# A change to a kernel

A Trainium2 kernel in raw Bass for eight cores. Each change is traced through the code before it is run; then its result is given, and at the end why.

## The inputs

From the reference program:

~~~python
kernel_name = 'mk_conv_preact_d1_conv_nchw384_be76ce'
_drawn_inputs = setup_inputs
def setup_inputs(seed: int = 0):
    np.random.seed(seed)
    _w = jnp.asarray
    def _rec_inputs():
        import jax
        import jax.numpy as jnp
        _gk = jax.random.key(seed)
        x = -4.65e-05 + 0.9999 * jax.random.normal(jax.random.fold_in(_gk, 1), (2, 384, 256, 256), jnp.float32)
        return x
    x = _rec_inputs()
    def _L0_conv_setup():
        import jax, jax.numpy as jnp
        import numpy as np
        B, DIM, H, W = (2, 384, 256, 256)
        HID = DIM * 1
        P = 8
        key = jax.random.key(seed)
        k0, k1, k2, k3, k4 = jax.random.split(key, 5)
        x = jax.random.normal(k0, (B, DIM, H, W), jnp.float32)
        fft_filter = jax.random.normal(k1, (HID, P, P // 2 + 1), jnp.float32)
        w_in = jax.random.normal(k2, (HID, DIM), jnp.float32) * (1.0 / np.sqrt(DIM))
        w_dw = jax.random.normal(k3, (HID, 1, 3, 3), jnp.float32) * (1.0 / 3.0)
        w_out = jax.random.normal(k4, (DIM, HID // 2), jnp.float32) * (1.0 / np.sqrt(HID // 2))
        return {'x': x, 'fft_filter': fft_filter, 'w_in': w_in, 'w_dw': w_dw, 'w_out': w_out}
    _L0_conv_all = _L0_conv_setup()
    _L0_conv_in = {k: v for k, v in _L0_conv_all.items() if k in ('fft_filter', 'w_in', 'w_dw', 'w_out', )}
    del _L0_conv_all
    return {
        "x": x,
        "L0_conv_fft_filter": _L0_conv_in["fft_filter"],
        "L0_conv_w_in": _L0_conv_in["w_in"],
        "L0_conv_w_dw": _L0_conv_in["w_dw"],
        "L0_conv_w_out": _L0_conv_in["w_out"],
    }
def setup_inputs(seed=0):
    import zlib
    import numpy as np
    out = dict(_drawn_inputs(seed))
    spreads = {}
    factors = {}
    for name, (base, spread) in spreads.items():
        noise = np.random.default_rng([zlib.crc32(name.encode()), seed]).standard_normal(out[name].shape)
        drawn = base * np.exp(spread * noise) if base else spread * noise
        out[name] = jnp.asarray(drawn.astype(out[name].dtype))
    for name, factor in factors.items():
        out[name] = (out[name] * factor).astype(out[name].dtype)
    return out
~~~

## The kernel

This version passes the check below. Parts that the changes do not touch are left out, as marked.

~~~python
from contextlib import ExitStack
import concourse.bass as bass
from concourse import mybir
F32 = mybir.dt.float32
F32R = mybir.dt.float32r
ALU = mybir.AluOpType
ACT = mybir.ActivationFunctionType
P = 128
EDGE = 8
NB, CH, H, W = 2, 384, 256, 256
CORES = 8
SIDE = H // 2
KT = CH // P
GROUPS = 32
CPG = CH // GROUPS
EPS = 1e-5
SR = 2 * EDGE
OWN = SIDE // SR
STRIPS = OWN + 1
TW = SIDE + 2
NPAIR = 4
PARTS = SIDE // (NPAIR * EDGE)
GROUPS_X = OWN * PARTS + 2
PC = NPAIR * EDGE
MOST = NPAIR + 1
UNIT = 2
XRING = 6
STRIP_PAIRS = PARTS * NPAIR + 1
PAIRS = OWN * STRIP_PAIRS + 2 * NPAIR + 1
UNITS = -(-PAIRS // UNIT)
# ... lines 31 to 48 stand in the diff
    first = g // PARTS * STRIP_PAIRS + g % PARTS * NPAIR
    return range(first, first + NPAIR + has_more(g)) if g < GROUPS_X else range(0)
def part_of(n):
    S, q = n // STRIP_PAIRS, n % STRIP_PAIRS
    p = min(q // NPAIR, (1 if S == OWN else PARTS - 1))
    return S * PARTS + p, q - p * NPAIR
FIRST_COLS = 3 * PC // 2
WINDOWS = ([(0, 1, SR - 1, 0, FIRST_COLS), (0, 1, SR - 1, FIRST_COLS, SIDE - FIRST_COLS)]
           + [(S, 0, SR, 0, SIDE) for S in range(1, OWN - 1)]
           + [(OWN - 1, 0, SR // 2, 0, SIDE), (OWN - 1, SR // 2, SR // 2, 0, SIDE), (OWN, 0, 1, 0, SIDE)])
# ... lines 59 to 96 left out
def bank_jobs(S, p):
# ... lines 98 to 101 left out
    few = len(pairs_of(g + 1)) < NPAIR
# ... lines 103 to 109 left out
def tensor_share(S, p, i):
    work, until = 0, 0
    for v in range(PARTS):
        pairs = pairs_of(S * PARTS + v + 1)
# ... lines 114 to 123 left out
    use, n = {}, 0
    for S in range(NW + 1):
# ... lines 126 to 142 left out
def dma_before(w):
    return sum(v < w for v in DMA_WINDOWS)
# ... lines 145 to 149 left out
    if tile == 1 and w in TENSOR_WINDOWS:
        return 0
    return (9 if tile == vector_first(w) else 8) - len(dma_taps(tile, w))
def centers_before(tile, w):
# ... lines 154 to 175 stand in the diff
        wi_lo = sb("wi_lo", [P, KT, CH], F32R)
        wo1_hi = sb("wo1_hi", [P, CH], F32R)
        wo1_lo = sb("wo1_lo", [P, CH], F32R)
        wo2_hi = sb("wo2_hi", [P, CH], F32R)
        wo2_lo = sb("wo2_lo", [P, CH], F32R)
        minus_one = sb("minus_one", [P, P], F32R)
        fil = sb("fil", [P, CH])
        dft_s = sb("dft_s", [P, P])
        dftt_s = sb("dftt_s", [P, P])
        taps = sb("taps", [P, KT, 10])
        beta = sb("beta", [P, KT])
# ... lines 187 to 205 stand in the diff
        gs = sem("gs")
        gp = sem("gp")
        ga = sem("ga")
        filter_made = sem("filter_made")
        fil_ready = sem("fil_ready")
        wi_split = sem("wi_split")
        wo_split = sem("wo_split")
        diag_ready = sem("diag_ready")
# ... lines 214 to 216 left out
        xt_in = [sem(f"xt_in{r}") for r in range(XRING)]
        b_done = sem("b_done")
        bx_ready = sem("bx_ready")
        rest_done = sem("rest_done")
        lo_ready = sem("lo_ready")
        a_done = sem("a_done")
# ... lines 223 to 240 left out
        stored = [sem(f"stored{m}") for m in range(KT)]
        late_res_in = [sem(f"late_res_in{m}") for m in range(KT)]
        late_x_in = sem("late_x_in")
        late_stored = sem("late_stored")
# ... lines 245 to 250 stand in the diff
            strip, r0, nr, c0, cols = WINDOWS[w]
            dst = acc[:, k, r0:r0 + nr, c0:c0 + cols]
            centers, by_dmas, others = [], [], []
            for di in (-1, 0, 1):
                for dj in (-1, 0, 1):
                    if k == 1 and w in TENSOR_WINDOWS:
                        continue
                    op = (dst, t_buf[:, strip % 2, k, r0 + 1 + di:r0 + 1 + di + nr, c0 + 1 + dj:c0 + 1 + dj + cols],
                          taps[:, k, (di + 1) * 3 + dj + 1:(di + 1) * 3 + dj + 2])
# ... lines 260 to 264 left out
        def tmp_of(w, k, i):
            return tmp[:, SUM_IN[k] if i == 0 else 1 - SUM_IN[k], area(w)[0]]
        def gelu2(w):
            rows, cols = area(w)
# ... lines 269 to 274 left out
        def y_of(w, m):
            if w == NW - 1:
                return y_last[:, m:m + 1]
            rows, cols = area(w)
            if w == NW - 2:
                return tmp[:, m // 2, SR // 2 * (m % 2):SR // 2 * (m % 2 + 1)]
            return y[:, m, rows, cols]
        def own(x, w, m):
            first, cols = win_strip(w) * SR - 1 + win_first(w), area(w)[1]
            return x[m, :, first:first + win_rows(w), cols]
        def bank(use):
            return ps[:, F_BANKS + M_BANKS + use % O_BANKS]
        def dft_bank(n):
            return ps[:, n % F_BANKS, 0:CH]
        def mix_bank(n):
            return ps[:, F_BANKS + n % M_BANKS, 0:CH]
        def t_bank(S, p, k):
            cols = PC if S < OWN else 2 * PC
            rows = SR if S < OWN else 1
            return bank(USE["t", S, p, k])[:, 0:rows * cols].rearrange("p (r c) -> p r c", c=cols)
# ... lines 295 to 309 stand in the diff
                if u >= XRING:
                    sp.wait_ge(b_done, (u - XRING + 1) * UNIT)
                pairs = min(UNIT, PAIRS - u * UNIT)
                sp.dma_start(xt[:, u % XRING, 0:pairs].rearrange("p q c -> p (q c)"), x_px[u, :, 0:pairs * CH]
                             ).then_inc(xt_in[u % XRING], 16)
            def store(w, m):
                if not 0 <= w < NW:
                    return
                if w >= NW - 2:
                    sp.wait_ge(emptied, USE["y", w, m, len(chunks(w)) - 1] + 1)
                elif w == NW - 3:
                    sp.wait_ge(late_res_in[m], 16)
                else:
                    sp.wait_ge(res_in[m], (w + 1) * 16)
                sp.dma_start(own(out, w, m), y_of(w, m)).then_inc(stored[m] if w < NW - 3 else late_stored, 16)
            def load_late_x():
                sp.wait_ge(gelu_ready, (NW - 3) * 2)
                sp.wait_ge(b_done, PAIRS)
                for w in (NW - 2, NW - 1):
# ... lines 329 to 349 stand in the diff
                    while u < UNITS and pairs and (u - XRING + 1) * UNIT <= pairs[-1] + 1 + AHEAD:
                        load(u)
                        u += 1
                    if p < 2:
# ... lines 354 to 360 left out
            for m in range(KT):
                sp.wait_ge(stored[m], (NW - 3) * 16)
            sp.wait_ge(late_stored, 3 * KT * 16)
        @block.gpsimd
        def _(pool):
            nc.gpsimd.memset(wo2_lo[0:P - LO].bitcast(F32), 0.0).then_inc(wo2_padded, 1)
            pool.wait_ge(stat_ready, KT)
# ... lines 368 to 377 left out
            def fence():
                fences[0] += 1
                pool.wait_ge(pool_step, fences[0])
                nc.gpsimd.tensor_tensor(pool_s[:, 1:2], pool_s[:, 0:1], pool_s[:, 0:1], ALU.add).then_inc(pool_step, 1)
            def add_pair(w, k):
# ... lines 383 to 386 left out
                pool.dma_start(tmp_of(w, k, 0), tmp_of(w, k, 1), accum_op=ALU.add).then_inc(pair_in[k], 16)
            def add_taps(w, k):
# ... lines 389 to 393 left out
                pool.dma_start(acc[:, k, *area(w)], tmp_of(w, k, 0), accum_op=ALU.add).then_inc(tap_in[k], 16)
# ... lines 395 to 403 left out
        def _(pe):
            pe.wait_ge(set_in, 176)
            nc.tensor.matmul(ps[:, 7, 0:CH], sel_s, filt_s, start=True, stop=True).then_inc(filter_made, 1)
# ... lines 407 to 410 left out
            def mean_share(bank):
                pe.wait_ge(gs, 13)
                for k in range(KT):
                    for c in range(KT):
                        mm = nc.tensor.matmul(ps[:, bank, k:k + 1], wi[:, c, k * P:(k + 1) * P], gst[:, 11:12],
                                              start=(c == 0), stop=(c == KT - 1))
                mm.then_inc(gp, 1)
            def forward(n):
                if n >= PAIRS:
                    return
                u, q = divmod(n, UNIT)
                if q == 0:
                    pe.wait_ge(xt_in[u % XRING], (u // XRING + 1) * 16)
                wait(pe, lo_ready, n - F_BANKS + 1)
                for k in range(KT):
                    mm = nc.tensor.matmul(dft_bank(n)[:, k * P:(k + 1) * P],
                                          xt[:, u % XRING, q, k * P:(k + 1) * P], dft_s[:],
                                          start=(k == 0), stop=(k == KT - 1))
                mm.then_inc(b_done, 1)
            def rest(n):
                if n >= PAIRS or n in LOW_BY_VECTOR:
                    return
# ... lines 433 to 446 stand in the diff
                    nc.tensor.matmul(mix_bank(n), hi, wi_lo[:, k], start=False, stop=False)
# ... lines 448 to 456 stand in the diff
                pairs = pairs_of(g)
                if k == 0:
                    pe.wait_ge(tf_ready, pairs[-1] + 1)
                    if g == 0:
                        pe.wait_ge(beta_ready, 1)
                        pe.wait_ge(fil_ready, 1)
                use = USE["t", S, p, k]
                wait(pe, emptied, use - O_BANKS + 1)
                for q in range(NPAIR):
                    o = t_bank(S, p, k)
                    if S == OWN:
                        o = o[:, 0, q * 2 * EDGE:(q + 1) * 2 * EDGE].rearrange("p (a c) -> p a c", a=2)
                        px = by_patch[:, :, 0]
                    else:
                        o = o[:, :, q * EDGE:(q + 1) * EDGE]
                        px = dftt_s[:]
                    mm = nc.tensor.matmul(o, tf[:, pairs[q] % TFRING, k * P:(k + 1) * P], px,
                                          start=True, stop=True)
                mm.then_inc(d_done, 1)
            def inverse_right(S):
                use = USE["right", S]
                pairs = pairs_of(min((S + 1) * PARTS, GROUPS_X) - 1)
                wait(pe, emptied, use - O_BANKS + 1)
# ... lines 480 to 486 left out
            def outward(w, m, n):
# ... lines 488 to 491 left out
                wait(pe, emptied, use - O_BANKS + 1)
# ... lines 493 to 498 left out
                nc.tensor.matmul(o, wo1_lo[:, mw], g1_hi[:, r0:r1, cols], start=False, stop=False)
                nc.tensor.matmul(o, wo1_hi[:, mw], g1_lo[:, r0:r1, cols], start=False, stop=False)
                nc.tensor.matmul(o, wo2_hi[:, mw], g2[:, r0:r1, cols], start=False, stop=False)
                nc.tensor.matmul(o, wo2_lo[:, mw], g2[:, r0:r1, cols],
# ... lines 503 to 505 left out
            def sum_taps(w):
# ... lines 507 to 509 left out
                for n, (r0, r1) in enumerate(chunks(w)):
                    use = USE["taps", w, n]
                    wait(pe, emptied, use - O_BANKS + 1)
                    o = bank(use).rearrange("p (r c) -> p r c", c=SIDE)
                    for tap in range(9):
                        di, dj = tap // 3, tap % 3
                        mm = nc.tensor.matmul(o, tap_diag(tap),
# ... lines 517 to 526 stand in the diff
                through_mixing(n)
            mean_share(6)
            pe.wait_ge(wo_split, 4)
            pe.wait_ge(wo2_padded, 1)
            for S in range(NW + 1):
                for p in range(PARTS):
                    pairs = pairs_of(S * PARTS + p + 1)
                    for i, jobs in enumerate(bank_jobs(S, p)):
                        if i < len(pairs):
                            through_mixing(pairs[i])
# ... lines 537 to 539 left out
                        sum_taps(SUMMED_AFTER[S, p])
        @block.scalar
        def _(act):
            def evacuate_forward(n):
# ... lines 544 to 558 stand in the diff
                    act.wait_ge(tap[k], taps_before(k, w + 1))
                    if k == 2:
                        act.wait_ge(g_ready, w * 2 + 1)
            def evacuate_inverse(S, p, k):
                done = KT * (S * PARTS + p) + S
                rows, cols = (1, 2 * PC) if S == OWN else (SR, PC)
# ... lines 565 to 567 left out
                nc.scalar.activation(t_buf[:, S % 2, k, 2:2 + rows, 1 + p * cols:1 + (p + 1) * cols],
                                     t_bank(S, p, k), ACT.Identity, bias=beta[:, k:k + 1]).then_inc(emptied, 1)
            def evacuate_right(S):
                act.wait_ge(d_done, KT * min((S + 1) * PARTS, GROUPS_X) + S + 1)
                rows = 1 if S == OWN else SR
                for k in range(KT):
                    last = nc.scalar.activation(t_buf[:, S % 2, k, 2:2 + rows, TW - 1],
                                                bank(USE["right", S])[:, k * SR:k * SR + rows],
                                                ACT.Identity, bias=beta[:, k:k + 1])
                last.then_inc(emptied, 1)
            def evacuate_out(w, m, n):
                if w >= NW - 2:
                    return
# ... lines 581 to 586 stand in the diff
                nc.scalar.activation(dst, bank(USE["y", w, m, n])[:, 0:(r1 - r0) * c
                                                                  ].rearrange("p (r c) -> p r c", c=c),
                                     ACT.Identity).then_inc(emptied, 1)
            def evacuate(name, *which):
                {"t": evacuate_inverse, "right": evacuate_right, "y": evacuate_out}[name](*which)
            def halo(S, k):
# ... lines 593 to 596 left out
                nc.scalar.activation(t_buf[:, S % 2, k, 0:2], t_buf[:, (S - 1) % 2, k, SR:SR + 2],
                                     ACT.Identity).then_inc(halo_ready, 1)
            def make_diag():
                act.wait_ge(b_done, PAIRS)
                for n in range(9):
                    nc.scalar.activation(tap_diag(n), minus_one[:].bitcast(F32), ACT.Copy,
                                         scale=taps[:, 1, n:n + 1]).then_inc(diag_made, 1)
            def evacuate_taps(w, n):
# ... lines 605 to 608 left out
                nc.scalar.activation(acc[:, 1, r0:r1], bank(USE["taps", w, n]).rearrange("p (r c) -> p r c", c=SIDE),
                                     ACT.Copy, scale=-1.0).then_inc(emptied, 1)
            def center(w, k, h):
                if not 0 <= w < NW:
                    return
                if h == 0:
# ... lines 615 to 620 stand in the diff
                    ins = nc.scalar.activation(dst[:, rows], src[:, rows], ACT.Copy, scale=weight)
                if h == 1:
                    ins.then_inc(center_ready[k], 1)
            def product(w, k, i, h):
                if not dma_taps(k, w):
                    return
                if h == 0:
                    if (k, i) == (2, 0):
                        act.wait_ge(emptied, t_there(w))
                        wait(act, halo_ready, win_strip(w) * KT)
                        wait(act, pair_in[0], dma_before(w) * 16)
                    elif k == 2:
                        wait(act, tap_in[0], dma_before(w) * 16)
                    else:
                        act.wait_ge((pair_in if i == 0 else tap_in)[2], dma_before(w + 1) * 16)
                _, src, weight = dw_ops(w, k)[1][i]
                rows = half_rows(w, h)
                ins = nc.scalar.activation(tmp_of(w, k, i)[:, rows], src[:, rows], ACT.Copy, scale=weight)
                if h == 1:
                    ins.then_inc(tmp_ready, 1)
            def gelu(w, k, h):
# ... lines 642 to 648 left out
                src = (acc[:, 0] if k == 0 else acc[0:LO, 2])[:, *area(w)]
                dst = src if k == 0 else gelu2(w)
                rows = half_rows(w, h)
                if rows.stop > rows.start:
                    ins = nc.scalar.activation(dst[:, rows], src[:, rows], ACT.Gelu)
                if h == 1:
                    ins.then_inc(gelu_ready, 1)
            def leading_part(w, k, h):
                if not 0 <= w < NW:
                    return
# ... lines 659 to 664 stand in the diff
                if rows.stop > rows.start:
# ... lines 666 to 681 stand in the diff
                def halves(task, *which):
                    return [lambda h=h: task(*which, h) for h in range(2)]
                def whole(task, *which):
                    return [lambda: task(*which)]
# ... lines 686 to 734 left out
                        (c0, [], m[2][:1], m[2][1:], []),
                        (m[3], c1, g2nd[:1], g2nd[1:], []),
                        (h0 + h1, h2, l2, g0[:1], g0[1:]),
                    )
# ... lines 739 to 781 stand in the diff
                done[0] += 1
                ins.then_inc(gs, 1)
                dve.wait_ge(gs, done[0])
            v = [gst[:, n:n + 1] for n in range(12)]
            link(nc.vector.tensor_reduce(v[0], mv[:, :, 0], mybir.AxisListType.X, ALU.add))
            dve.wait_ge(gp, 1)
            link(nc.vector.tensor_scalar(v[9], ps[:, 4, 0:1], -1.0, None, ALU.mult))
            link(nc.vector.tensor_scalar(off[:, 0], mv[:, :, 0], v[9], None, ALU.add))
            link(nc.vector.tensor_tensor(off[:, 1], off[:, 0], off[:, 0], ALU.mult))
            link(nc.vector.tensor_tensor(off[:, 2], off[:, 1], mv[:, :, 1], ALU.add))
            link(nc.vector.tensor_reduce(v[3], off[:, 2], mybir.AxisListType.X, ALU.add))
            dve.wait_ge(gp, 2)
            link(nc.vector.tensor_scalar(v[4], ps[:, 5, 0:1], EPS, None, ALU.add))
            dve.wait_ge(ga, 1)
            link(nc.vector.reciprocal(v[6], v[5]))
            link(nc.vector.tensor_tensor(v[7], v[6], v[6], ALU.mult))
            link(nc.vector.tensor_tensor(v[8], v[7], v[4], ALU.mult))
            link(nc.vector.tensor_scalar(v[7], v[8], -0.5, 1.5, ALU.mult, ALU.add))
            link(nc.vector.tensor_tensor(v[10], v[6], v[7], ALU.mult))
            for k in range(KT):
                nc.vector.tensor_scalar(wi_hi[:, k], wi[:, k], v[10], None, ALU.mult).then_inc(wi_split, 1)
                dve.wait_ge(wi_split, 2 * k + 1)
                nc.vector.scalar_tensor_tensor(wi_lo[:, k], wi[:, k], v[10], wi_hi[:, k].bitcast(F32),
                                               ALU.mult, ALU.subtract).then_inc(wi_split, 1)
            link(nc.vector.tensor_tensor(v[11], v[9], v[10], ALU.mult))
            dve.wait_ge(zeroed, 2)
            dve.wait_ge(fil_ready, 1)
            def filtered(n):
                dve.wait_ge(a_done, n + 1)
# ... lines 811 to 813 left out
                nc.vector.tensor_tensor(tf[:, n % TFRING], mix_bank(n), fil[:], ALU.mult).then_inc(tf_ready, 1)
                low_part(n + AHEAD)
            def low_part(n):
                if n not in LOW_BY_VECTOR:
                    return
                dve.wait_ge(bx_ready, n + 1)
                if n == LOW_BY_VECTOR.start:
                    dve.wait_ge(lo_ready, n)
                wait(dve, a_done, n - BXRING + 1)
                nc.vector.tensor_tensor(bx_lo[:, n % BXRING], dft_bank(n), bx_hi[:, n % BXRING].bitcast(F32),
                                        ALU.subtract).then_inc(lo_ready, 1)
            def window(w):
                def first(k, op):
                    dst, src, weight = op
# ... lines 828 to 833 stand in the diff
                    if n == 0 and k != vector_first(w):
                        dve.wait_ge(center_ready[k], centers_before(k, w + 1))
                    wait(dve, tap[k], taps_before(k, w) + n)
                    nc.vector.scalar_tensor_tensor(dst, src, weight, dst, ALU.mult, ALU.add).then_inc(tap[k], 1)
                def product(k):
                    second = 2 if w in TENSOR_WINDOWS else 0
                    dve.wait_ge(gelu_ready, w * 2 + (2 if k == second else 1))
                    if k == 0:
                        if w in TENSOR_WINDOWS:
                            dve.wait_ge(emptied, USE["taps", w, len(chunks(w)) - 1] + 1)
# ... lines 844 to 846 left out
                        nc.vector.tensor_tensor(a, a, acc[:, 0, *area(w)], ALU.mult).then_inc(g_ready, 1)
                    else:
                        a = acc[P - LO:P, 2, *area(w)]
                        nc.vector.tensor_tensor(a, a, gelu2(w), ALU.mult).then_inc(g_ready, 1)
# ... lines 851 to 869 left out
            def rest_of_g(w, k):
                dve.wait_ge(g1_ready if k == 1 else g2_ready, w * 2 + 1)
                wait(dve, w_done, products_before(there_before(w)))
                if k == 1:
                    nc.vector.tensor_tensor(g1_lo[:, *area(w)], acc[:, 1, *area(w)],
                                            g1_hi[:, *area(w)].bitcast(F32), ALU.subtract).then_inc(g1_ready, 1)
                else:
                    nc.vector.tensor_tensor(g2[0:LO, *area(w)], acc[P - LO:P, 2, *area(w)],
                                            g2[P - LO:P, *area(w)].bitcast(F32), ALU.subtract).then_inc(g2_ready, 1)
            def plus_x(w, i):
# ... lines 880 to 887 left out
                nc.vector.tensor_tensor(y_rows, bank(use)[:, 0:(r1 - r0) * SIDE].rearrange("p (r c) -> p r c", c=SIDE),
                                        y_rows, ALU.add).then_inc(emptied, 1)
# ... lines 890 to 892 left out
            nc.vector.tensor_tensor(beta[:], ps[:, 6, 0:KT], taps[:, :, 9], ALU.mult).then_inc(beta_ready, 1)
            for S in range(NW + 1):
# ... lines 895 to 907 left out
                elif w == NW - 1:
                    ops = last_taps[6:7] + rests[:1] + last_taps[7:9] + rests[1:]
                    left = last_taps[9:] + last_products
# ... lines 911 to 927 left out
                at = 0
                for p in range(PARTS):
                    pairs = pairs_of(S * PARTS + p + 1)
                    for i in range(len(pairs) + 1):
# ... lines 932 to 938 left out
                        at = until
                        if i < len(pairs):
                            filtered(pairs[i])
def _constants(np):
    rows = np.arange(EDGE)
# ... lines 944 to 963 left out
    dft = np.zeros((2, EDGE, EDGE, 2, n))
    for patch in range(2):
        dft[patch, :, :, patch, :] = basis.transpose(1, 2, 0)
    dft = dft.reshape(P, P).astype(np.float32)
    entries = np.stack(entries).reshape(n, -1)
    select = np.concatenate([entries, entries]).T.astype(np.float32)
    group = np.arange(P) // (CPG // KT)
    group_mean = ((group[:, None] == group[None, :]) / CPG).astype(np.float32)
    return {"dft": dft, "dft_t": dft.T, "select": select, "group_mean": group_mean,
            "diag": -np.eye(P, dtype=np.float32)}
def kernel(x, L0_conv_fft_filter, L0_conv_w_in, L0_conv_w_dw, L0_conv_w_out):
    import numpy as np
    import concourse.bacc as bacc
    from concourse.bass_utils import run_bass_kernel_spmd as run
    order = np.concatenate([np.arange(P), HID2 + np.arange(P), np.arange(P, HID2), HID2 + np.arange(P, HID2)])
    inner = np.arange(CH).reshape(P, KT).T.reshape(-1)
    x = np.asarray(x)
    w_in, w_dw, w_out = np.asarray(L0_conv_w_in), np.asarray(L0_conv_w_dw), np.asarray(L0_conv_w_out)
    fft = np.asarray(L0_conv_fft_filter)
    shared = {"w_in": w_in[order].T[inner], "w_out": w_out.T, **_constants(np)}
    shared = {k: np.ascontiguousarray(v) for k, v in shared.items()}
# ... lines 985 to 996 stand in the diff
            px = np.zeros((UNITS, P, UNIT, CH), np.float32)
            for g in range(GROUPS_X):
                S, p = g // PARTS, g % PARTS
                for q in range(NPAIR + has_more(g)):
                    if S < OWN:
                        pair = patches[2 * S:2 * S + 2, p * NPAIR + q]
                    else:
                        pair = patches[n - 1, 2 * (p * NPAIR + q):2 * (p * NPAIR + q) + 2]
# ... lines 1005 to 1018 stand in the diff
    out = nc.dram_tensor("out", (KT, P, SIDE, SIDE), F32, kind="ExternalOutput").ap()
    conv_kernel(nc, *args, out)
    r = run(nc, [{f"in_{n}": m[n] for n in names} for m in maps], core_ids=list(range(CORES)))
    images = []
    for b in range(NB):
        quarters = []
        for c in range(CORES // NB):
            turn = slice(None, None, -1 if c // 2 else 1), slice(None, None, -1 if c % 2 else 1)
            quarters.append(r.results[b * (CORES // NB) + c]["out"].reshape(CH, SIDE, SIDE)[(slice(None), *turn)])
        images.append(np.concatenate([np.concatenate(quarters[:2], axis=2), np.concatenate(quarters[2:], axis=2)],
                                     axis=1))
    return np.stack(images)
~~~

## The check

Each version is built for the chip and then run in the instruction-level simulator with its race detector on. The run must end, and the outputs must be finite and agree with the reference within bounds. A version can fail by a data race, a semaphore race, a deadlock, NaN or inf, wrong values, a read of memory that it has not written, or a refusal by the build. The simulator fills memory that was never written with NaN and refuses most reads of bytes that still belong to an earlier tile.

## Change 1, to the kernel above

~~~diff
--- before.py
+++ after.py
@@ -31,18 +31,33 @@
 AHEAD = 3
 BXRING = AHEAD + 2
 TFRING = 2 * NPAIR + 1
-LOW_BY_VECTOR = range(AHEAD, 2 * STRIP_PAIRS + NPAIR)
+STASH = 24
+KEPT = STASH - 2
+PRE = STASH + AHEAD
+LOW_BY_VECTOR = range(PRE, 2 * STRIP_PAIRS + NPAIR)
 def rests_before(n):
     return n - len(range(LOW_BY_VECTOR.start, min(max(n, LOW_BY_VECTOR.start), LOW_BY_VECTOR.stop)))
 F_BANKS, M_BANKS, O_BANKS = 3, 2, 3
 EARLY = 16
 BN = 512
 CHUNK = 2048
-NCHUNK = H * W // CHUNK
+LEFT = H * W - STASH * P
+HEAD = LEFT % CHUNK
+SIZES = [HEAD] + LEFT // CHUNK * [CHUNK]
+NCHUNK = len(SIZES)
 IN_PIECES = KT * NCHUNK - 2
 RING = 6
+SMALL_FROM, UNITS_FROM, SPLITS_AT = 2, 6, 12
+ENTRIES = 1 + LEFT // BN
+MERGED = 22
 HID2 = CH // 2
 LO = HID2 - P
+def stash_unit_chunk(u):
+    return UNITS_FROM + 3 * u // 2
+def stash_pairs_at(n):
+    return [p for p in range(STASH) if stash_unit_chunk(p // UNIT) + 7 + p % UNIT == n]
+def entries_before(c):
+    return 1 + sum(SIZES[:c]) // BN
 def has_more(g):
     return g % PARTS == PARTS - 1 or g == GROUPS_X - 1
 def pairs_of(g):
@@ -154,22 +169,24 @@
     return sum(tile != vector_first(v) and not (tile == 1 and v in TENSOR_WINDOWS) for v in range(w))
 def taps_before(tile, w):
     return sum(vector_taps(tile, v) for v in range(w))
-def conv_kernel(nc, x_all, x_px, x_own, w_in, w_out, w_dw, filt, dft, dft_t, select, group_mean, diag, out):
+def conv_kernel(nc, x_head, x_all, x_px, x_own, w_in, w_out, w_dw, filt, dft, dft_t, select, group_mean, diag, out):
     with ExitStack() as ctx:
         def sb(name, shape, dt=F32):
             return ctx.enter_context(nc.sbuf_tensor(name, shape, dt))
         def sem(name):
             return ctx.enter_context(nc.semaphore(name))
         t_buf = sb("t_buf", [P, 2, KT, SR + 2, TW])
+        with nc.sbuf_tensor("kept", [P, KEPT, 2, CH], F32R) as kept:
+            pass
         acc = sb("acc", [P, KT, SR, SIDE])
+        g1_hi = sb("g1_hi", [P, SR, SIDE], F32R)
+        g1_lo = sb("g1_lo", [P, SR, SIDE], F32R)
+        g2 = sb("g2", [P, SR, SIDE], F32R)
         y = sb("y", [P, KT, SR, SIDE])
         xt = sb("xt", [P, XRING, UNIT, CH])
         bx_hi = sb("bx_hi", [P, BXRING, CH], F32R)
         bx_lo = sb("bx_lo", [P, BXRING, CH], F32R)
         tmp = sb("tmp", [P, TMPS, SR, SIDE])
-        g1_hi = sb("g1_hi", [P, SR, SIDE], F32R)
-        g1_lo = sb("g1_lo", [P, SR, SIDE], F32R)
-        g2 = sb("g2", [P, SR, SIDE], F32R)
         pool_s = sb("pool_s", [P, 2])
         tf = sb("tf", [P, TFRING, CH])
         wi_hi = sb("wi_hi", [P, KT, CH], F32R)
@@ -187,19 +204,27 @@
         mv = sb("mv", [P, KT, 2])
         off = sb("off", [P, 3, KT])
         gst = sb("gst", [P, 12])
-        gmean_s = tmp[:, 0].rearrange("p a b -> p (a b)")[:, 0:P]
+        tmp0 = tmp[:, 0].rearrange("p a b -> p (a b)")
+        gmean_s = tmp0[:, 0:P]
+        sel_s = tmp0[0:40, P:2 * P]
+        filt_s = tmp0[0:40, 2 * P:2 * P + CH]
+        diag_s = tmp0[:, 2 * P + CH:3 * P + CH]
+        wo_raw = tmp0[:, 3 * P + CH:3 * P + 3 * CH].rearrange("p (k c) -> p k c", k=2)
         wi = tmp[:, 1].rearrange("p a b -> p (a b)")[:, 0:KT * CH].rearrange("p (k c) -> p k c", k=KT)
         ring = t_buf[:].rearrange("p a k r c -> p (a k r c)")[:, 0:RING * CHUNK].rearrange("p (n c) -> p n c", n=RING)
-        y0 = y[:, 0].rearrange("p a b -> p (a b)")
-        y1 = y[:, 1].rearrange("p a b -> p (a b)")
-        bnst = y0[:, 0:NCHUNK * (CHUNK // BN) * 6]
-        sel_s = y1[0:40, 0:P]
-        filt_s = y1[0:40, P:P + CH]
-        diag_s = y1[:, P + CH:2 * P + CH]
-        wo_raw = y1[:, 2 * (P + CH):2 * (P + CH) + 2 * CH].rearrange("p (k c) -> p k c", k=2)
+        y2 = y[:, 2].rearrange("p a b -> p (a b)")
+        bnst = y2[:, 512:512 + ENTRIES * 6]
+        ac_st = y2[:, 1280:1280 + KT * STASH * 6].rearrange("p (k c) -> p k c", k=KT)
+        dcs = y2[:, 1728:1728 + KT * STASH * 2].rearrange("p (k n a) -> p k n a", k=KT, a=2)
+        few = [y2[:, 1888 + n:1889 + n] for n in range(16)]
+        few_mv, few_st = y2[:, 1888:1892], y2[:, 1892:1898]
+        acc_free, g_free, y_free = 8, 16, KEPT
         ps = ctx.enter_context(nc.psum_tensor("ps", [P, 8, 512], F32))
         set_in = sem("set_in")
         chunk_in = [sem(f"chunk_in{r}") for r in range(RING)]
+        few_made = sem("few_made")
+        ac_done = sem("ac_done")
+        merged = sem("merged")
         piece_in = [[sem(f"piece_in{n}_{i}") for i in range(CHUNK // BN)] for n in range(KT * NCHUNK - IN_PIECES)]
         chunk_used = sem("chunk_used")
         stat_ready = sem("stat_ready")
@@ -245,6 +270,10 @@
         def wait(eng, s, value):
             if value > 0:
                 eng.wait_ge(s, value)
+        def hi_of(n):
+            return kept[:, n, 0] if n < KEPT else bx_hi[:, n % BXRING]
+        def lo_of(n):
+            return kept[:, n, 1] if n < KEPT else bx_lo[:, n % BXRING]
         def t_whole(S):
             return USE["right", S] + 1
         def dw_ops(w, k):
@@ -295,15 +324,14 @@
         block = ctx.enter_context(nc.Block())
         @block.sync
         def _(sp):
-            for dst, src in ((wi[:], w_in.rearrange("(k p) o -> p k o", p=P)),
-                             (gmean_s, group_mean),
-                             (wo_raw[:, 0], w_out[0:P]),
-                             (wo_raw[0:LO, 1], w_out[P:HID2]),
-                             (wo_raw[P - LO:P, 1], w_out[P:HID2]),
-                             (diag_s, diag),
-                             (dft_s[:], dft), (dftt_s[:], dft_t), (sel_s, select), (filt_s, filt),
-                             (taps[:], w_dw.rearrange("(k p) o -> p k o", p=P))):
-                sp.dma_start(dst, src).then_inc(set_in, 16)
+            small = ((dft_s[:], dft), (diag_s, diag), (sel_s, select), (filt_s, filt),
+                     (wo_raw[:, 0], w_out[0:P]),
+                     (wo_raw[0:LO, 1], w_out[P:HID2]),
+                     (wo_raw[P - LO:P, 1], w_out[P:HID2]),
+                     (dftt_s[:], dft_t),
+                     (taps[:], w_dw.rearrange("(k p) o -> p k o", p=P)),
+                     (gmean_s, group_mean),
+                     (wi[:], w_in.rearrange("(k p) o -> p k o", p=P)))
             def load(u):
                 if u >= UNITS:
                     return
@@ -329,21 +357,29 @@
                     for m in range(KT):
                         sp.dma_start(y_of(w, m), own(x_own, w, m)).then_inc(late_x_in, 16)
             for n in range(KT * NCHUNK):
+                at = 2 * (n - SMALL_FROM)
+                for dst, src in small[max(at, 0):max(at + 2, 0)]:
+                    sp.dma_start(dst, src).then_inc(set_in, 16)
+                for u in range(STASH // UNIT):
+                    if n == stash_unit_chunk(u):
+                        load(u)
                 if n == KT * NCHUNK - EARLY:
-                    for u in range(2):
+                    for u in range(STASH // UNIT, STASH // UNIT + 2):
                         load(u)
                 wait(sp, chunk_used, n - RING + 1)
                 if n < IN_PIECES:
-                    sp.dma_start(ring[:, n % RING],
-                                 x_all[n // NCHUNK, n % NCHUNK]).then_inc(chunk_in[n % RING], 16)
+                    k, c = n // NCHUNK, n % NCHUNK
+                    sp.dma_start(ring[:, n % RING, 0:SIZES[c]], x_all[k, c - 1] if c else x_head[k]
+                                 ).then_inc(chunk_in[n % RING], 16)
                     continue
                 for i in range(CHUNK // BN):
                     piece = slice(i * BN, (i + 1) * BN)
-                    sp.dma_start(ring[:, n % RING, piece], x_all[n // NCHUNK, n % NCHUNK, :, piece]
+                    sp.dma_start(ring[:, n % RING, piece], x_all[n // NCHUNK, n % NCHUNK - 1, :, piece]
                                  ).then_inc(piece_in[n - IN_PIECES][i], 16)
-            for u in range(2, XRING):
+            u = STASH // UNIT + 2
+            while (u - XRING + 1) * UNIT <= PRE:
                 load(u)
-            u = XRING
+                u += 1
             for S in range(NW + 1):
                 for p in range(PARTS):
                     pairs = pairs_of(S * PARTS + p + 1)
@@ -433,14 +469,16 @@
                 if n == 0:
                     pe.wait_ge(diag_ready, 1)
                 pe.wait_ge(bx_ready, n + 1)
-                nc.tensor.matmul(dft_bank(n), minus_one[:], bx_hi[:, n % BXRING], start=False, stop=True,
+                if n < STASH:
+                    pe.wait_ge(ac_done, n + 1)
+                nc.tensor.matmul(dft_bank(n), minus_one[:], hi_of(n), start=False, stop=True,
                                  skip_group_check=True).then_inc(rest_done, 1)
             def mix(n):
                 pe.wait_ge(lo_ready, n + 1)
                 wait(pe, tf_ready, n - M_BANKS + 1)
                 for k in range(KT):
-                    hi = bx_hi[:, n % BXRING, k * P:(k + 1) * P]
-                    lo = bx_lo[:, n % BXRING, k * P:(k + 1) * P]
+                    hi = hi_of(n)[:, k * P:(k + 1) * P]
+                    lo = lo_of(n)[:, k * P:(k + 1) * P]
                     if n == 0:
                         pe.wait_ge(wi_split, 2 * (k + 1))
                     nc.tensor.matmul(mix_bank(n), hi, wi_hi[:, k], start=(k == 0), stop=False)
@@ -448,9 +486,11 @@
                     mm = nc.tensor.matmul(mix_bank(n), lo, wi_hi[:, k], start=False, stop=(k == KT - 1))
                 mm.then_inc(a_done, 1)
             def through_mixing(n):
-                forward(n + AHEAD)
+                if n + AHEAD >= PRE:
+                    forward(n + AHEAD)
                 mix(n)
-                rest(n + AHEAD - 1)
+                if n + AHEAD - 1 >= PRE:
+                    rest(n + AHEAD - 1)
             by_patch = dftt_s[:].rearrange("f (a r c) -> f a r c", a=2, c=EDGE)
             def inverse(S, p, k):
                 g = S * PARTS + p
@@ -517,10 +557,9 @@
                                               t_buf[:, win_strip(w) % 2, 1, r0 + di:r1 + di, dj:dj + SIDE],
                                               start=(tap == 0), stop=(tap == 8))
                     mm.then_inc(summed, 1)
-            for n in range(AHEAD):
+            for n in range(PRE):
                 forward(n)
-                if n < AHEAD - 1:
-                    rest(n)
+                rest(n)
             for n in range(2):
                 group_sum(n, 4 + n)
             for n in pairs_of(0):
@@ -544,15 +583,19 @@
                 if n >= PAIRS:
                     return
                 act.wait_ge(b_done, n + 1)
-                wait(act, a_done, n - BXRING + 1)
-                nc.scalar.activation(bx_hi[:, n % BXRING], dft_bank(n), ACT.Identity).then_inc(bx_ready, 1)
+                if n < STASH:
+                    first = dft_bank(n).rearrange("p (k a f) -> p k a f", k=KT, a=2)[:, :, :, 0]
+                    nc.scalar.activation(dcs[:, :, n], first, ACT.Identity)
+                if n - BXRING >= KEPT:
+                    act.wait_ge(a_done, n - BXRING + 1)
+                nc.scalar.activation(hi_of(n), dft_bank(n), ACT.Identity).then_inc(bx_ready, 1)
             def evacuate_rest(n):
                 if n >= PAIRS or n in LOW_BY_VECTOR:
                     return
                 act.wait_ge(rest_done, rests_before(n) + 1)
                 if n == LOW_BY_VECTOR.stop:
                     act.wait_ge(lo_ready, n)
-                nc.scalar.activation(bx_lo[:, n % BXRING], dft_bank(n), ACT.Identity).then_inc(lo_ready, 1)
+                nc.scalar.activation(lo_of(n), dft_bank(n), ACT.Identity).then_inc(lo_ready, 1)
             def buffer_free(S, k):
                 if S >= 2:
                     w = S - 1
@@ -581,6 +624,8 @@
                 act.wait_ge(w_done, products_before(w) + m * len(chunks(w)) + n + 1)
                 if n == 0:
                     wait(act, stored[m], there_before(w) * 16)
+                    if w == 0:
+                        act.wait_ge(a_done, y_free)
                 r0, r1 = chunks(w)[n]
                 dst = y_of(w, m)[:, r0 - win_first(w):r1 - win_first(w)]
                 c = dst.shape[2]
@@ -615,6 +660,8 @@
                     act.wait_ge(emptied, t_there(w))
                     wait(act, halo_ready, win_strip(w) * KT)
                     wait(act, (g_ready, g1_ready, g2_ready)[k], there_before(w) * 2)
+                    if w == 0:
+                        act.wait_ge(a_done, acc_free)
                 dst, src, weight = dw_ops(w, k)[0][0]
                 rows = half_rows(w, h)
                 if rows.stop > rows.start:
@@ -659,6 +706,8 @@
                 if h == 0:
                     act.wait_ge(g_ready, w * 2 + (2 if k == 1 else 1))
                     wait(act, w_done, products_before(there_before(w)))
+                    if w == 0:
+                        act.wait_ge(a_done, g_free)
                 half = slice(0, P) if k == 1 else slice(P - LO, P)
                 rows = slice(win_first(w) + half_rows(w, h).start, win_first(w) + half_rows(w, h).stop)
                 at = half, rows, area(w)[1]
@@ -666,16 +715,12 @@
                     ins = nc.scalar.activation((g1_hi if k == 1 else g2)[at], acc[:, k][at], ACT.Identity)
                 if h == 1:
                     ins.then_inc(g1_ready if k == 1 else g2_ready, 1)
-            for n in range(AHEAD):
+            for n in range(PRE):
                 evacuate_forward(n)
-                if n < AHEAD - 1:
-                    evacuate_rest(n)
+                evacuate_rest(n)
             act.wait_ge(gs, 7)
             nc.scalar.activation(gst[:, 5:6], gst[:, 4:5], ACT.Sqrt).then_inc(ga, 1)
             act.wait_ge(zeroed, 2)
-            for n in pairs_of(0):
-                evacuate_forward(n + AHEAD)
-                evacuate_rest(n + AHEAD - 1)
             act.wait_ge(beta_ready, 1)
             for S in range(NW + 1):
                 w = S
@@ -739,43 +784,91 @@
                 for p in range(PARTS):
                     pairs = pairs_of(S * PARTS + p + 1)
                     for i in range(MOST):
-                        if i < len(pairs):
+                        if i < len(pairs) and pairs[i] + AHEAD >= PRE:
                             evacuate_forward(pairs[i] + AHEAD)
                         for task in between[p][i]:
                             task()
-                        if i < len(pairs):
+                        if i < len(pairs) and pairs[i] + AHEAD - 1 >= PRE:
                             evacuate_rest(pairs[i] + AHEAD - 1)
                         for job in bank_jobs(S, p)[i]:
                             evacuate(*job)
         @block.vector
         def _(dve):
-            dve.wait_ge(set_in, 176)
-            nc.vector.tensor_copy(minus_one[:], diag_s).then_inc(diag_ready, 1)
-            for k, hi in enumerate((wo1_hi, wo2_hi)):
-                nc.vector.tensor_copy(hi[:], wo_raw[:, k]).then_inc(wo_split, 1)
-            dve.wait_ge(wo_split, 2)
-            for k, (hi, lo) in enumerate(((wo1_hi, wo1_lo), (wo2_hi, wo2_lo))):
-                rows = slice(P - LO if k else 0, P)
-                nc.vector.tensor_tensor(lo[rows], wo_raw[rows, k], hi[rows].bitcast(F32),
-                                        ALU.subtract).then_inc(wo_split, 1)
-            dve.wait_ge(filter_made, 1)
-            nc.vector.tensor_copy(fil[:], ps[:, 7, 0:CH]).then_inc(fil_ready, 1)
+            def split_weights():
+                dve.wait_ge(set_in, 176)
+                nc.vector.tensor_copy(minus_one[:], diag_s).then_inc(diag_ready, 1)
+                for k, hi in enumerate((wo1_hi, wo2_hi)):
+                    nc.vector.tensor_copy(hi[:], wo_raw[:, k]).then_inc(wo_split, 1)
+                dve.wait_ge(wo_split, 2)
+                for k, (hi, lo) in enumerate(((wo1_hi, wo1_lo), (wo2_hi, wo2_lo))):
+                    rows = slice(P - LO if k else 0, P)
+                    nc.vector.tensor_tensor(lo[rows], wo_raw[rows, k], hi[rows].bitcast(F32),
+                                            ALU.subtract).then_inc(wo_split, 1)
+                dve.wait_ge(filter_made, 1)
+                nc.vector.tensor_copy(fil[:], ps[:, 7, 0:CH]).then_inc(fil_ready, 1)
+            def kept_statistics(n):
+                dve.wait_ge(bx_ready, n + 1)
+                both = dft_bank(n).rearrange("p (k a f) -> p k a f", k=KT, a=2)
+                for k in range(KT):
+                    ins = nc.vector.bn_stats(ac_st[:, k, n * 6:(n + 1) * 6], both[:, k, :, 1:])
+                ins.then_inc(ac_done, 1)
+            made = [0]
+            def few_link(ins):
+                made[0] += 1
+                ins.then_inc(few_made, 1)
+                dve.wait_ge(few_made, made[0])
+            def kept_entry(k):
+                dve.wait_ge(ac_done, STASH)
+                few_link(nc.vector.bn_aggr(few_mv[:, 0:2], ac_st[:, k]))
+                few_link(nc.vector.bn_stats(few_st, dcs[:, k].rearrange("p n a -> p (n a)")))
+                few_link(nc.vector.bn_aggr(few_mv[:, 2:4], few_st))
+                few_link(nc.vector.tensor_tensor(few[10], few[0], few[0], ALU.mult))
+                few_link(nc.vector.tensor_tensor(few[11], few[10], few[1], ALU.add))
+                few_link(nc.vector.tensor_scalar(few[12], few[3], float(STASH), None, ALU.mult))
+                few_link(nc.vector.tensor_scalar(few[13], few[11], STASH * (P - 2) / 2, None, ALU.mult))
+                for half in range(2):
+                    at = 3 * half
+                    few_link(nc.vector.memset(bnst[:, at:at + 1], STASH * P / 2))
+                    few_link(nc.vector.tensor_scalar(bnst[:, at + 1:at + 2], few[2], 1 / EDGE, None, ALU.mult))
+                    few_link(nc.vector.tensor_tensor(bnst[:, at + 2:at + 3], few[12], few[13], ALU.add))
+            last = entries_before(MERGED) - 1
+            aggregated = bnst[:, last * 6:]
             for n in range(KT * NCHUNK):
                 k, c = n // NCHUNK, n % NCHUNK
+                if n == SPLITS_AT:
+                    split_weights()
                 if c == 0 and k:
                     dve.wait_ge(stat_ready, k)
+                    kept_entry(k)
                 if n < IN_PIECES:
                     dve.wait_ge(chunk_in[n % RING], (n // RING + 1) * 16)
-                for i in range(CHUNK // BN):
+                for i in range(SIZES[c] // BN):
                     if n >= IN_PIECES:
                         dve.wait_ge(piece_in[n - IN_PIECES][i], 16)
-                    at = (c * (CHUNK // BN) + i) * 6
+                    at = (entries_before(c) + i) * 6
                     ins = nc.vector.bn_stats(bnst[:, at:at + 6],
                                              ring[:, n % RING, i * BN:(i + 1) * BN])
                 ins.then_inc(chunk_used, 1)
+                for pair in stash_pairs_at(n):
+                    kept_statistics(pair)
+                if k == KT - 1 and c == MERGED - 1:
+                    dve.wait_ge(chunk_used, n + 1)
+                    nc.vector.bn_aggr(mv[:, k], bnst[:, 0:(last + 1) * 6]).then_inc(merged, 1)
+                    dve.wait_ge(merged, 1)
+                    seen = STASH * P + sum(SIZES[:MERGED])
+                    for half in range(2):
+                        at = 3 * half
+                        nc.vector.memset(aggregated[:, at:at + 1], seen / 2).then_inc(merged, 1)
+                        nc.vector.tensor_copy(aggregated[:, at + 1:at + 2], mv[:, k, 0:1]).then_inc(merged, 1)
+                        nc.vector.tensor_scalar(aggregated[:, at + 2:at + 3], mv[:, k, 1:2], seen / 2, None,
+                                                ALU.mult).then_inc(merged, 1)
                 if c == NCHUNK - 1:
+                    if k == 0:
+                        kept_entry(0)
                     dve.wait_ge(chunk_used, n + 1)
-                    nc.vector.bn_aggr(mv[:, k], bnst).then_inc(stat_ready, 1)
+                    if k == KT - 1:
+                        dve.wait_ge(merged, 7)
+                    nc.vector.bn_aggr(mv[:, k], aggregated if k == KT - 1 else bnst).then_inc(stat_ready, 1)
             dve.wait_ge(stat_ready, KT)
             done = [0]
             def link(ins):
@@ -828,6 +921,8 @@
                     dve.wait_ge(emptied, t_there(w))
                     wait(dve, halo_ready, win_strip(w) * KT)
                     wait(dve, g_ready if k == 0 else g2_ready, there_before(w) * 2)
+                    if w == 0:
+                        dve.wait_ge(a_done, acc_free)
                     nc.vector.tensor_scalar(dst, src, weight, None, ALU.mult).then_inc(tap[k], 1)
                 def other(k, n, op):
                     dst, src, weight = op
@@ -985,12 +1080,16 @@
     reverse = (-np.arange(EDGE)) % EDGE
     maps = []
     for b in range(NB):
-        image = np.ascontiguousarray(x[b][inner].reshape(KT, P, NCHUNK, CHUNK).transpose(0, 2, 1, 3))
         for c in range(CORES // NB):
             turn = slice(None, None, -1 if c // 2 else 1), slice(None, None, -1 if c % 2 else 1)
             mine = x[b][(slice(None), *turn)]
             taps = w_dw[order][:, 0][(slice(None), *turn)]
             filt = fft[order][:, reverse] if c // 2 != c % 2 else fft[order]
+            outside = np.ones((H, W), bool)
+            for q in range(STASH):
+                S, at = divmod(q, STRIP_PAIRS)
+                outside[S * SR:(S + 1) * SR, at * EDGE:(at + 1) * EDGE] = False
+            left = mine[inner][:, outside].reshape(KT, P, LEFT)
             n = SIDE // EDGE + 1
             patches = mine[inner, :n * EDGE, :n * EDGE].reshape(CH, n, EDGE, n, EDGE).transpose(1, 3, 2, 4, 0)
             patches = patches.reshape(n, n, EDGE * EDGE, CH)
@@ -1005,14 +1104,15 @@
                     u, at = divmod(pairs_of(g)[q], UNIT)
                     px[u, :pair.shape[0] * EDGE * EDGE, at] = pair.reshape(-1, CH)
             maps.append({
-                "x_all": image,
+                "x_head": np.ascontiguousarray(left[:, :, :HEAD]),
+                "x_all": np.ascontiguousarray(left[:, :, HEAD:].reshape(KT, P, LEFT // CHUNK, CHUNK).transpose(0, 2, 1, 3)),
                 "x_px": px.reshape(UNITS, P, UNIT * CH),
                 "x_own": np.ascontiguousarray(mine[:, :SIDE, :SIDE].reshape(KT, P, SIDE, SIDE)),
                 "w_dw": np.ascontiguousarray(np.concatenate([taps.reshape(CH, 9), filt[:, 0, 0:1]], axis=1)),
                 "filt": np.ascontiguousarray(filt.reshape(CH, -1).T),
                 **shared,
             })
-    names = ("x_all", "x_px", "x_own", "w_in", "w_out", "w_dw", "filt", "dft", "dft_t", "select", "group_mean", "diag")
+    names = ("x_head", "x_all", "x_px", "x_own", "w_in", "w_out", "w_dw", "filt", "dft", "dft_t", "select", "group_mean", "diag")
     nc = bacc.Bacc("TRN2", target_bir_lowering=False, num_devices=CORES)
     args = [nc.dram_tensor(f"in_{n}", maps[0][n].shape, mybir.dt.from_np(maps[0][n].dtype),
                            kind="ExternalInput").ap() for n in names]
~~~

### Trace

1. The diff in order.
 - Constants: STASH 24, KEPT 22, PRE 27; LOW_BY_VECTOR now starts at 27. With PARTS 4, STRIP_PAIRS 17 and PAIRS 145, LEFT = 65536 − 3072 = 62464, HEAD = 1024, NCHUNK = 31, IN_PIECES = 91, ENTRIES = 123.
 - Memory: `kept` is allocated and released ahead of `acc`; g1_hi, g1_lo and g2 move behind `acc`. Small weights move to tmp0. bnst, ac_st, dcs and few sit in y2.
 - Semaphores few_made, ac_done and merged are new.
 - SP: the small loads are spread over chunks, and stash units are loaded among them.
 - PE: forward and rest run for 27 pairs up front.
 - ACT: dcs copies, and waits on a_done for window 0.
 - DVE: statistics of kept pairs come from the PSUM bank; a merge at chunk 21 of k=2.
 - Host: x_head and x_all without the 24 pairs.

2. Overlay in bytes. `kept` is 22·2·384·4 = 67584 per partition, 3072 per pair. If its release lets `acc` start at the same address, acc covers 0..24576 (pairs 0..7), the three g buffers reach 49152 (pairs up to 15), and y starts there. `kept` ends at 67584, which is float 4608 of y, i.e. y2[512]. `bnst = y2[:, 512:...]` begins exactly there. `acc_free, g_free, y_free = 8, 16, KEPT` match 24576/3072, 49152/3072 and 22. Peak space is no worse, since acc, g and y alone exceed `kept`.

3. y2 contents. bnst is 512..1250, ac_st 1280..1712, dcs 1728..1872, few 1888..1904. Nothing overlaps. tmp0: gmean 0..128, sel to 256, filt to 640, diag to 768, wo_raw to 1536 of 2048. Both halves of `wo_raw[..., 1]` are loaded. Are these inputs read before their arrival? `small` has 11 entries sent at n = 2..7, and both PE and `split_weights` wait for `set_in, 176`. Closed.

4. Does SP deadlock in the chunk loop? Stash units go at chunks 6,7,9,10,12,13,15,16,18,19,21,22. load(6) at n=15 waits b_done 2. forward(1) follows rest(0) on PE, which needs ac_done 1. DVE gives it after chunk 13, and chunks to 14 are already issued. load(7) at 16 needs forward(3), so ac_done 3, after chunk 14. load(11) at 22 needs b_done 12, so rest(10), after chunk 20. Pair 23 falls at chunk 30, the last of k=0, just before `kept_entry(0)` waits for ac_done 24. `split_weights` at chunk 12 gives diag_ready before pair 0's statistics at 13. The early SP loop moves on.

5. Loads after the stash. At n=77, load(12) and load(13) wait b_done 14 and 16. The while loop loads u=14..18; load(18) waits b_done 26, reached by the prelude's forward(25). The main loop goes on from 19: b_done 28 needs forward(27), issued in through_mixing(24), and its loop condition `28 <= pairs[-1] + 4` agrees. Every unit gets one load.

6. PE/ACT/DVE handshake in the prelude. evacuate_forward(n) writes dcs, then `hi_of(n)` with bx_ready. DVE waits bx_ready n+1, reads the bank and gives ac_done. rest(n) waits both before writing that bank. ACT reads the bank again only after rest_done. So no two engines share the dft bank, as the Trainium skill's PSUM page demands. The read of dcs by `kept_entry` comes after bx_ready of a later ACT instruction; the page on PSUM calls ScalarE strict FIFO, and the increment is on that later instruction's completion. Ordered.

7. The ring after `kept`. Pairs 22..26 take bx slots 2,3,4,0,1. Pair 27 takes slot 2 and `if n - BXRING >= KEPT` gives a wait for a_done 23, so mix(22) is over. For n=26 no wait is needed, as slot 1 is fresh. lo_ready: ACT raises it to 27, `low_part(27)` waits for 27 and runs from filtered(24); at 38 ACT waits lo_ready 38. rests_before agrees, counting from 27. Main loops skip exactly the pairs below 27 on both PE and ACT, so the removed `pairs_of(0)` loop has left nothing missing.

8. Statistics arithmetic. Each kept pair gives 2·63 AC coefficients. Under an orthonormal basis the squared deviation is 48·var(dc) + 3024·E[ac²], and the mean is mean(dc)/8. The code halves this: `few[3]·24` plus `few[11]·1512`, count 1536 per half. That matches, with every dependent step linked through few_made. That entry 0 of the basis is DC lies in left-out lines; `filt[:, 0, 0:1]` as the DC gain is consistent with it.

9. bnst indexing. chunk 0 fills entries 1,2; chunk 1 starts at 3; chunk 30 ends at 122. For k=2 at c=21, entries 0..86 are merged and written into entry 86; `aggregated` then covers 86..122. merged reaches 1 + 6 = 7, waited before the last bn_aggr. entries_before(22) = 87, so chunk 22 does not touch entry 86. `kept_entry(k)` for k>0 waits stat_ready k first.

10. Is `bn_stats` legal on `both[:, k, :, 1:]`, a [P, 2, 63] PSUM read? One PSUM input on VectorE and under 512 elements are within the page's rules. The Trainium skill does not say how the instruction's shape is checked; this stays a small doubt.

11. Host data. `outside` clears strip 0's columns at 0..16 and strip 1's at 0..6, matching pair q at patch rows 2S, 2S+1. `left` uses `mine[inner]`, the same channel order as px. Shapes [3,128,1024] and [3,30,128,2048] fit `x_head[k]` and `x_all[k, c - 1]`.

12. Later writers of the overlay. ACT center and DVE first wait a_done 8 at w=0. leading_part waits 16, and rest_of_g follows it through g1_ready or g2_ready. evacuate_out waits 22 before y. Windows above 0 come later on the same engines. Does the wait for 22 stall? bank_jobs is left out; if window 0's output falls in S=1, PE calls through_mixing(21) first there (pairs of g=5 start at 21) before that slot's jobs, so a_done 22 arrives. The waits for 8 and 16 need pairs mixed within S=0, and window 0 already needs pairs 0..7 through t_there(0). gelu's destination `gelu2` is in left-out lines; its writes in a g buffer would have only the tap waits. Nothing printed places it there.

13. Weighing. No printed line gives a fault. The riskiest new access is the write of `acc`, g and y over `kept` while mix may still read it. It is closed by `a_done` waits of 8, 16 and 22, which equal the byte counts. Remaining doubts are gelu2's place and the 3-D bn_stats. The forecast is a pass.

Verdict before the run: it passes the check (chance of passing: 80 in 100).

### Result

The version passed the check. It also gave the right result on a Trainium2 chip.

## Why change 1 passed

A near version failed with a data race:

~~~text
PsumBankConflict: PSUM bank conflict (core 0): DVE READ(ps) and the earlier Activation READ(ps) both use PSUM bank 0, partitions 0-31, and nothing orders them: the earlier instruction is Activation instruction #2 and engine DVE is only synchronized with Activation instructions through #0.
Prior Instruction I-4458 : ACT Activation out=[dt.float32r@kept_set:[[16896, 128], [1, 384]]] in=[dt.float32@ps_set:[[4096, 128], [1, 384]], 0, 1, 0] func=ActivationFunctionType.Identity  update:S[bx_ready]++1
Current Instruction I-6137 : DVE BNStats wait:S[b_done]>=1 out=[dt.float32@y_set+5376:[[6144, 128], [1, 6]]] in=[dt.float32@ps_set+1:[[4096, 128], [64, 2], [1, 63]]] 
~~~

From that version to this one:

~~~diff
--- before.py
+++ after.py
@@ -808,5 +808,5 @@
                 nc.vector.tensor_copy(fil[:], ps[:, 7, 0:CH]).then_inc(fil_ready, 1)
             def kept_statistics(n):
-                dve.wait_ge(b_done, n + 1)
+                dve.wait_ge(bx_ready, n + 1)
                 both = dft_bank(n).rearrange("p (k a f) -> p k a f", k=KT, a=2)
                 for k in range(KT):
@@ -820,5 +820,4 @@
             def kept_entry(k):
                 dve.wait_ge(ac_done, STASH)
-                dve.wait_ge(bx_ready, STASH)
                 few_link(nc.vector.bn_aggr(few_mv[:, 0:2], ac_st[:, k]))
                 few_link(nc.vector.bn_stats(few_st, dcs[:, k].rearrange("p n a -> p (n a)")))
~~~

The easiest place to break was `kept_statistics`, which reads the bank that ACT is emptying. If DVE too waits only for `b_done`, `forward(n)` releases both engines at once: ACT for its `dcs` copy and for the copy into `hi_of(n)`, DVE for `bn_stats` on `both[:, k, :, 1:]`. `dve.wait_ge(bx_ready, n + 1)` puts DVE after the second ACT copy, since that copy carries the increment.

The near version had `dve.wait_ge(b_done, n + 1)` there. Its message names the pair: I-4458, the ACT copy into `kept_set` with `update:S[bx_ready]++1`, and I-6137, BNStats with `wait:S[b_done]>=1`, both reading PSUM bank 0. The rule is in the message and on the skill's PSUM page: two engines may not access one bank and quadrant at the same time, reads against reads included.

The second hunk drops `dve.wait_ge(bx_ready, STASH)`. It had ordered the `dcs` reads; now `ac_done` at `STASH` implies it, as DVE raises `ac_done` only after its own `bx_ready` wait.

The other end is closed too: `rest(n)` waits for `bx_ready` and `ac_done`, so PE writes the bank after both readers.

The trace in hindsight. The forecast was right. Step 6 decided it: its `bx_ready` before `ac_done` chain is the order that the near version lacked. Steps 2 and 12 close the other large risk, the overlay of `kept`, for the writers that are printed.

Step 10 is not false, but it leans on a figure that the pages do not give for `bn_stats` where it says "under 512 elements are within the page's rules". The pages give 512 as a limit on a matmul's output columns, not on `bn_stats`; this operand has 2·63 = 126 elements per partition.

Step 2 took the address reuse as a condition. Steps 8 (basis order) and 12 (`bank_jobs`, `t_there`, `gelu2`) rested partly on left-out lines. The pass settles the doubt over the [P, 2, 63] operand; for `gelu2` it shows only that the detector reported no race.

To carry over. When a change adds a second engine's read of a PSUM bank that another engine is already evacuating, check that the new reader waits for the first reader's completion and not only for the matmul's, because two reads of one bank and quadrant also collide.
